# A change to a kernel

A Trainium2 kernel in raw Bass. Each change is traced through the code before it is run; then its result is given, and at the end why.

## The inputs

The reference program's inputs, by name, type and shape:

~~~text
L0_attn_x: float32 [16, 256, 128]
L0_attn_w_q: float32 [128, 1024]
L0_attn_w_k: float32 [128, 1024]
L0_attn_w_v: float32 [128, 2048]
L0_attn_w_a: float32 [128, 16]
L0_attn_w_b: float32 [128, 16]
L0_attn_w_g: float32 [128, 2048]
L0_attn_w_out: float32 [2048, 128]
L0_attn_A_log: float32 [16]
L0_attn_dt_bias: float32 [16]
L0_attn_conv_q: float32 [1024, 4]
L0_attn_conv_k: float32 [1024, 4]
L0_attn_conv_v: float32 [2048, 4]
L0_attn_norm_w: float32 [128]
L0_ffn_gate_w: float32 [8, 128]
L0_ffn_wg: float32 [8, 128, 176]
L0_ffn_wu: float32 [8, 128, 176]
L0_ffn_wd: float32 [8, 176, 128]
L0_ffn_swg: float32 [128, 352]
L0_ffn_swu: float32 [128, 352]
L0_ffn_swd: float32 [352, 128]
~~~

## The kernel

This version passes the check below. Parts that the changes do not touch are left out, as marked.

~~~python
from contextlib import ExitStack
import concourse.bass as bass
from concourse import mybir
F32 = mybir.dt.float32
I32 = mybir.dt.int32
ALU = mybir.AluOpType
ACT = mybir.ActivationFunctionType
AX_X = mybir.AxisListType.X
P = 128
HEADS = 16
DK = 64
DV = 128
TAPS = 4
TILES = 2
TOK = TILES * P
PAD = TAPS - 1
BLOCKS = 2 * HEADS * DK // P
QBLOCKS = BLOCKS // 2
GROUPS = 8
SUPERS = 4
HALF = P // 2
SUB = 16
SUBS = P // SUB
LEVELS = (16, 32)
EXPERTS = 8
INTER = 176
UNIT = 2 * INTER
CHUNKS = EXPERTS // 2 + 1
HID = CHUNKS * UNIT
RSQRT_MAGIC = float(0x5F3759DF)
LN_EPS = 1e-5
L2_EPS = 1e-6
RMS_EPS = 1e-5
Q_SCALE = DK ** -0.5
C_ID, C_LE, C_GT, C_YM = 0, 128, 256, 384
C_IND = C_YM + 64 * len(LEVELS)
C_SUB = C_IND + 4 * HEADS - 2
C_END = C_SUB + SUB * SUB
def build_layer(nc, x, w_q, w_k, w_v, w_a, w_b, w_g, w_out, A_log, dt_bias, conv_q, conv_k, conv_v,
                norm_w, gate_w, wg, wu, wd, swg, swu, swd, consts, out):
    batches = x.shape[0]
    with ExitStack() as ctx:
        def sb(name, shape, dt=F32):
            return ctx.enter_context(nc.sbuf_tensor(name, shape, dt))
        def sem(name):
            return ctx.enter_context(nc.semaphore(name))
# ... lines 47 to 67 left out
        qkT = sb("qkT", [P, BLOCKS, TOK])
        eb = sb("eb", [P, GROUPS, 4, P])
        nt = sb("nt", [P, GROUPS, 4, P])
        inverses = sb("inverses", [P, 2, SUPERS, 8, HALF])
        tinv = inverses[:, 0]
        winv = inverses[:, 1]
        ymid = sb("ymid", [P, SUPERS, 8, HALF])
        vr = sb("vr", [P, TILES, HEADS, DV])
        ysol = sb("ysol", [P, TILES, HEADS, DV])
        state = sb("state", [P, HEADS // 2, DV])
        ktok = sb("ktok", [P, HEADS, DK])
        kscale = sb("kscale", [P, HEADS])
        small = sb("small", [P, 26, 2 * 32])
# ... lines 81 to 99 left out
        hT = hTbuf[:, :]
        flat_state = state[:, :, :].rearrange("p j d -> p (j d)")
        flat_ktok = ktok[:, :, :].rearrange("p h d -> p (h d)")
        def sub_tile(t, i):
            return t[:, 512 * i:512 * (i + 1)].rearrange("p (q a b) -> p q a b", q=2, a=SUB)
        sub_n, sub_w = sub_tile(flat_state, 0), sub_tile(flat_state, 1)
        sub_t, sub_prod = sub_tile(flat_ktok, 0), flat_ktok[:, 512:1024]
        shape = (GROUPS * 4, SUBS, SUB, SUB)
        sub_in = nc.dram_tensor("sub_in", shape, F32, kind="Internal").ap()
        sub_out = nc.dram_tensor("sub_out", (2, *shape), F32, kind="Internal").ap()
        def by_partition(d):
            return d.rearrange("g b s t -> g (b s t)").rearrange("g (b n) -> (g b) n", b=4)\
                .rearrange("p (q s t) -> p q s t", q=2, s=SUB)
        def heads_of(g):
            q, par = (g % 4) // 2, g % 2
            return [8 * q + par + 2 * k for k in range(4)]
        def by_group(t, g):
            c, q, par = g // 4, (g % 4) // 2, g % 2
            v = t[:, c]
            v = v[:, 8 * q:8 * q + 8]
            if len(v.shape) == 3:
                return v.rearrange("p (k two) d -> p two k d", two=2)[:, par]
            return v.rearrange("p (k two) -> p two k", two=2)[:, par]
        def over_cols(v, n):
            return v.unsqueeze(2).broadcast_to([P, v.shape[1], n])
        def over_heads(v, n):
            return v.unsqueeze(1).broadcast_to([P, n, v.shape[1]])
        banks = [ctx.enter_context(nc.psum_tensor(f"bank{i}", [P, 512], F32)) for i in range(8)]
        units = [(k, c) for k in range(CHUNKS) for c in range(TILES)]
        UNITS_AHEAD = 3
        EARLY_DECAYS = 3
        def merges(experts):
            pairs = []
            for n in LEVELS:
                pairs += [[("Y", n, s), ("Y", n, s + 1)] for s in range(0, SUPERS, 2)]
                pairs += [[("TY", n, s), ("WY", n, s)] for s in range(SUPERS)]
            after = [[("vt", 0)], [("vt", 4)], [("v", 4)], [("vt", 1)], [("v", 5)], [("vt", 5)], [("v", 6)], [("qk_", 0)],
                     [("v", 7), ("vt", 2)], [("vt", 6), ("qk_", 1)], [("qk_", 2), ("qk_", 3)], [("ktok", 0), ("ktok", 1)]]
            order = [("v", i) for i in range(4)]
            if experts:
                order += [("up", 0)]
                for u in range(1, UNITS_AHEAD + 1):
                    order += [("weigh", u - 1)] + expert_steps(u)
            for i, (pair, extra) in enumerate(zip(pairs, after)):
                u = UNITS_AHEAD + 1 + i
                order += [pair[0]]
                if experts and u <= len(units):
                    order += [("weigh", u - 1)]
                order += [pair[1]]
                if experts:
                    order += expert_steps(u)
                order += extra
                if experts and u == len(units) + 2:
                    order += [("outputs",)]
            order += [("Y64", 0), ("qk_", 4), ("Y64", 1), ("Y64", 2), ("qk_", 5), ("Y64", 3), ("vt", 3)]
            order += [("W64", 0), ("vt", 7), ("W64", 1), ("qk_", 6), ("W64", 2), ("W64", 3), ("qk_", 7)]
            return order
        def expert_steps(u):
            out_ = []
            if u < len(units):
                out_ += [("up", u)]
            if 1 <= u <= len(units):
                out_ += [("flip", u - 1)]
            if 2 <= u < len(units) + 2:
                out_ += [("down", u - 2)]
            return out_
        def all_expert_steps():
            out_ = []
            for u in range(len(units) + 2):
                if 1 <= u <= len(units):
                    out_ += [("weigh", u - 1)]
                out_ += expert_steps(u)
            return out_
        vt_order = [i for what, i, *_ in merges(False) if what == "vt"]
        def banks_of(steps):
            out_ = []
            for what, *at in steps:
                if what == "up":
                    out_ += [("up1", *at), ("up2", *at)]
                elif what == "flip":
                    out_ += [("zT", *at)]
                elif what not in ("down", "weigh"):
                    out_ += [(what, *at)]
            return out_
        def fill_order(attention, experts):
            if not attention:
                return [("hT", 0), ("route", 0)] + [("down_", c) for c in range(TILES)] + banks_of(all_expert_steps())
            order = ([("hT", 0), ("route", 0)] if experts else []) + [("xT", 0), ("ab", 0)]
            order += [("qk", i) for i in range(4)]
            for i in range(4):
                order += [("gate", i), ("qk", 4 + i)]
            order += [("gam", 0), ("norms", 0)] + [("decay", g) for g in range(EARLY_DECAYS)]
            order += [("normsT", 0)] + [("decay", g) for g in range(EARLY_DECAYS, GROUPS)]
            order += [("kk", g) for g in range(GROUPS)]
            if experts:
                order += [("down_", c) for c in range(TILES)]
            order += banks_of(merges(experts))
            order += [("y", g) for g in range(4)] + [("gate", i) for i in range(4, GROUPS)] + [("state", q) for q in range(2)]
            order += [("ks", g) for g in range(4, 8)] + [("o", g) for g in range(4)]
            order += [("y", g) for g in range(4, 8)]
            order += [(k, g) for g in range(4, 8) for k in ("o", "qs")]
            order += [("oT", g) for g in range(4)] + [("attn", 0)]
            order += [("oT", g) for g in range(4, 8)] + [("attn", 1)]
            return order
        def assign(order):
            fill_at, before, last_in, turns, held = {}, {}, {}, [0] * 8, {}
            n = 0
            for key in order:
                if key[0] == "outputs":
                    held = {}
                    continue
                while n % 8 in held:
                    n += 1
                b = n % 8
                n += 1
                fill_at[key] = (b, turns[b])
                turns[b] += 1
                if b in last_in:
                    before[key] = last_in[b]
                last_in[b] = key
                if key[0] == "down_":
                    held[b] = key
            return fill_at, before
        fill_at, before = {}, {}
        bank_filled = [sem(f"bank_filled{i}") for i in range(8)]
        def bank(*key):
            return banks[fill_at[key][0]]
        def full(*key):
            return bank_filled[fill_at[key][0]]
        def await_fill(eng, *key):
            b, t = fill_at[key]
            eng.wait_ge(bank_filled[b], t + 1)
# ... lines 232 to 251 left out
        y_masked = sem("y_masked")
        p_ready = sem("p_ready")
        kscale_ready = sem("kscale_ready")
        ktok_ready = sem("ktok_ready")
        y64_ready = sem("y64_ready")
        full_ready = sem("full_ready")
# ... lines 258 to 283 left out
        route_exps = sem("route_exps")
        w_exp_ready = sem("w_exp_ready")
        sg_ready = sem("sg_ready")
        sgw_ready = sem("sgw_ready")
        z_ready = sem("z_ready")
        zT_ready = sem("zT_ready")
        out_ready = sem("out_ready")
        out_stored = sem("out_stored")
        dve_step = sem("dve_step")
        conv_step = sem("conv_step")
        norms_read = sem("norms_read")
        x2_done = sem("x2_done")
        zT_used = sem("zT_used")
        w_part = sem("w_part")
        loop_sems = bank_filled + [squares_ready, sums_ready,
            v_tap3, v_conv_step, v_conv_done, vT_ready, norm_copied, sub_stored, sub_loaded, sub_solved,
            inv_stored, inv_loaded, inv_zeroed, conv_step, norms_read, x2_done, zT_used, w_part, x_loaded, x_normed, xT_ready, ab_args, ab_exps, g_ready, tap3_done, conv_done, qk_ready, sq_ready,
            v_ready, gm_ready, gamma_ready, decay_ready, b_ready, bm_ready, B_ready, nt_ready,
            w_ready, t_ready, y_masked, p_ready, kscale_ready, ktok_ready, y64_ready, full_ready, r_ready, r1_ready,
            y_ready, state_ready, o_copied, o_ready, o_squares, sgate_ready, gated, oT_ready, x2_normed, hT_ready,
            route_args, route_exps, w_exp_ready, sg_ready, sgw_ready, z_ready, zT_ready, out_ready, out_stored,
            dve_step]
        weights_in = sem("weights_in")
        raw_in = sem("raw_in")
        prep_done = sem("prep_done")
        def level(n):
            return LEVELS.index(n)
        read_by = {
            "xT": lambda i: (xT_ready, 1), "ab": lambda i: (ab_args, 1), "qk": lambda i: (conv_done, i + 1),
            "v": lambda i: (v_conv_done, i + 1), "vt": lambda i: (v_ready, vt_order.index(i) + 1), "gam": lambda i: (gamma_ready, 1), "decay": lambda g: (decay_ready, g + 1),
            "norms": lambda i: (norm_copied, 1), "normsT": lambda i: (norms_read, 1), "kk": lambda g: (nt_ready, g + 1),
            "qk_": lambda g: (p_ready, g + 1), "ktok": lambda q: (ktok_ready, q + 1),
            "Y": lambda n, s: (y_masked, SUPERS * level(n) + s + 1),
            "TY": lambda n, s: (t_ready, SUPERS * level(n) + s + 1),
            "WY": lambda n, s: (w_ready, SUPERS * level(n) + s + 1),
            "Y64": lambda s: (y64_ready, s + 1), "W64": lambda s: (full_ready, s + 1),
            "y": lambda g: (y_ready, g + 1), "state": lambda q: (state_ready, q + 1), "o": lambda g: (o_copied, g + 1),
            "ks": lambda g: (r1_ready, g - 3), "qs": lambda g: (o_ready, g - 3), "gate": lambda i: (sgate_ready, i + 1),
            "oT": lambda g: (oT_ready, g + 1), "attn": lambda c: (x2_done, c + 1), "hT": lambda i: (hT_ready, 1),
            "route": lambda i: (route_args, 1), "down_": lambda c: (out_ready, c + 1),
            "up1": lambda u: (sg_ready, u + 1), "up2": lambda u: (z_ready, u + 1), "zT": lambda u: (zT_ready, u + 1),
        }
        def claim(pe, *key):
            if key in before:
                what, *at = before[key]
                pe.wait_ge(*read_by[what](*at))
        def sm(i, n=32):
            return small[:, i, 0:TILES * n].rearrange("p (c n) -> p c n", c=TILES)
        ab_arg, ab_exp, abt1, abt2, abt3, abt4 = (sm(i) for i in range(6))
        g_tok, beta_tok, m_tok, b_tok = (sm(6 + i, HEADS) for i in range(4))
        z_qk, rs_qk = sm(10), sm(11)
        gamma = small[:, 12, 0:HEADS]
        neg_gamma = small[:, 12, HEADS:2 * HEADS]
        o_ssq, o_fac, o_z = sm(13, HEADS), sm(14, HEADS), sm(15, HEADS)
        nw1, nw2 = small[:, 16, :], small[:, 17, :]
        rt = [sm(18 + i, EXPERTS) for i in range(7)]
        rtmax = small[:, 25, 0:2]
        rtsum = small[:, 25, 2:4]
        wexp = sb("wexp", [P, TILES, EXPERTS + 2])
        with nc.Block() as block:
            @block.sync
            def _(sp):
                loads = [
# ... lines 347 to 359 left out
                for k in range(CHUNKS):
                    src = flat_wd[UNIT * k:UNIT * (k + 1), :] if k < CHUNKS - 1 else swd
                    loads.append((w_down[:, k, 0:2, :], src[0:2 * P, :].rearrange("(j p) h -> p j h", p=P)))
                    loads.append((w_down[0:UNIT - 2 * P, k, 2, :], src[2 * P:UNIT, :]))
# ... lines 364 to 368 left out
            def _(act):
                raw = [
                    (w_o[:, :, :], w_out.rearrange("(h d) n -> d h n", d=DV)),
                    (norm_col[:, :], norm_w.rearrange("(d one) -> d one", one=1)),
                    (decay_row[:, :], A_log.partition_broadcast(P)),
                ]
                for dst, src in raw:
                    act.dma_start(dst, src).then_inc(raw_in, 16)
                act.wait_ge(raw_in, 16 * len(raw))
                nc.scalar.activation(decay_row[:, :], decay_row[:, :], ACT.Exp).then_inc(prep_done, 1)
            @block.vector
            def _(dve):
                nc.vector.memset(wexp[:, :, EXPERTS:EXPERTS + 2], 1.0)
                for e in range(EXPERTS):
                    nc.vector.memset(rank_row[:, e:e + 1], float(EXPERTS - e))
                dve.wait_ge(raw_in, 16 * 3)
                nc.vector.tensor_scalar(w_o[:, :, :], w_o[:, :, :], norm_col[:, 0:1], None, ALU.mult)
                dve.wait_ge(prep_done, 1)
                nc.vector.tensor_scalar(decay_row[:, :], decay_row[:, :], -1.0, None, ALU.mult)
        def turn_of(b_in, b_out):
# ... lines 389 to 395 left out
            def tiles_of_seq(t, b):
                at = slice(b, b + 1) if isinstance(b, int) else bass.ds(b, 1)
                return t[at, :, :].rearrange("o (c p) d -> p (o c) d", p=P)
            with nc.Block() as block:
                @block.sync
                def _(sp):
                    if attention:
                        sp.dma_start(xin[:, :, :], tiles_of_seq(x, b_in)).then_inc(x_loaded, 16)
                        sp.wait_ge(nt_ready, GROUPS)
                        n_rows = nt[:, :, :, :].rearrange("p g k t -> p (g k) t")
                        for k in range(SUBS):
# ... lines 407 to 427 left out
                def _(pe):
                    T = nc.tensor
                    def mm(o, l, r, start=True, stop=True):
                        return T.matmul(o, l, r, start=start, stop=stop)
                    def experts_input():
                        claim(pe, "hT", 0)
                        pe.wait_ge(x2_normed, 1)
                        for c in range(TILES):
                            last = T.transpose(bank("hT", 0)[:, c * P:(c + 1) * P], xn2[:, c, :], ident)
                        last.then_inc(full("hT", 0), 1)
                        claim(pe, "route", 0)
                        pe.wait_ge(hT_ready, 1)
                        for c in range(TILES):
                            last = mm(bank("route", 0)[:, EXPERTS * c:EXPERTS * (c + 1)], hT[:, c * P:(c + 1) * P], w_route[:, :])
                        last.then_inc(full("route", 0), 1)
                    def up(u):
                        k, c = units[u]
                        for what, w in (("up1", w_up1), ("up2", w_up2)):
                            claim(pe, what, u)
                            mm(bank(what, u)[:, 0:UNIT], hT[:, c * P:(c + 1) * P],
                               w[:, UNIT * k:UNIT * (k + 1)]).then_inc(full(what, u), 1)
                    def flip(u):
                        k, c = units[u]
                        claim(pe, "zT", u)
                        pe.wait_ge(z_ready, u + 1)
                        for j in range(3):
                            w = min(P, UNIT - j * P)
                            last = T.transpose(bank("zT", u)[0:w, j * P:(j + 1) * P], zf[u % 2][:, j * P:j * P + w], ident)
                        last.then_inc(full("zT", u), 1)
                    def down(u):
                        k, c = units[u]
                        pe.wait_ge(zT_ready, u + 1)
                        for j in range(3):
                            w = min(P, UNIT - j * P)
                            last = mm(bank("down_", c)[:, 0:P], zT[u % 2][0:w, j * P:(j + 1) * P], w_down[0:w, k, j, :],
                                      start=(k == 0 and j == 0), stop=(k == CHUNKS - 1 and j == 2))
                        if k == CHUNKS - 1:
                            last.then_inc(full("down_", c), 1)
                        else:
                            last.then_inc(zT_used, 1)
                    fill = {"up": up, "flip": flip, "down": down}
                    if not attention:
                        experts_input()
# ... lines 471 to 488 left out
                    def project(what, i, w):
                        claim(pe, what, i)
                        for j in range(2):
                            last = mm(bank(what, i)[:, TOK * j:TOK * (j + 1)], w[:, (2 * i + j) * P:(2 * i + j + 1) * P], xT[:, :])
                        last.then_inc(full(what, i), 1)
                    def fill_gate(i):
                        c, n = i // 4, i % 4
                        claim(pe, "gate", i)
                        mm(bank("gate", i)[:, :], xT[:, c * P:(c + 1) * P],
                           w_gate[:, 512 * n:512 * (n + 1)]).then_inc(full("gate", i), 1)
                    for i in range(4):
                        project("qk", i, w_qk)
                    for i in range(4):
                        fill_gate(i)
                        project("qk", 4 + i, w_qk)
                    def decays(g):
                        claim(pe, "decay", g)
                        pe.wait_ge(gm_ready, g + 1)
                        mm(bank("decay", g)[:, :], gt_mask, gm[g % 2].rearrange("p h t -> p (h t)")).then_inc(full("decay", g), 1)
# ... lines 508 to 524 left out
                    last.then_inc(full("normsT", 0), 1)
                    for g in range(EARLY_DECAYS, GROUPS):
                        decays(g)
                    def head_T(h, c, block0):
                        po = DK * (h % 2)
                        return qkT[po:po + DK, block0 + h // 2, c * P:(c + 1) * P]
                    for g in range(GROUPS):
                        claim(pe, "kk", g)
                        pe.wait_ge(qk_ready, BLOCKS // 2)
# ... lines 534 to 540 left out
                    def fill_v(i):
                        project("v", i, w_val)
                    def fill_qk(g):
                        claim(pe, "qk_", g)
                        for k, h in enumerate(heads_of(g)):
                            last = mm(bank("qk_", g)[:, k * P:(k + 1) * P], head_T(h, g // 4, QBLOCKS), head_T(h, g // 4, 0))
                        last.then_inc(full("qk_", g), 1)
                    def fill_ktok(q):
                        claim(pe, "ktok", q)
                        for j in range(4):
                            last = T.transpose(bank("ktok", q)[:, j * P:(j + 1) * P], qkT[:, QBLOCKS + 4 * q + j, 0:P], ident)
                        last.then_inc(full("ktok", q), 1)
                    def fill_vt(i):
                        c, n = i // 4, i % 4
                        claim(pe, "vt", i)
                        pe.wait_ge(vT_ready, 2 * n + 2)
                        for k in range(4):
                            last = T.transpose(bank("vt", i)[:, k * P:(k + 1) * P], vT[:, 4 * n + k, c * P:(c + 1) * P], ident)
                        last.then_inc(full("vt", i), 1)
                    def fill_Y(n, s):
                        claim(pe, "Y", n, s)
                        if level(n) == 0:
                            pe.wait_ge(inv_loaded, 16 * SUBS)
                        else:
                            pe.wait_ge(t_ready, SUPERS * (level(n) - 1) + s + 1)
                        for i in range(8):
                            for lo in (0, HALF):
                                r = slice(lo, lo + HALF)
                                last = mm(bank("Y", n, s)[r, HALF * i:HALF * (i + 1)],
                                          nt[r, 2 * s + i // 4, i % 4, lo:lo + HALF], tinv[r, s, i, :])
                        last.then_inc(full("Y", n, s), 1)
                    def fill_TY(n, s):
                        claim(pe, "TY", n, s)
                        pe.wait_ge(y_masked, SUPERS * level(n) + s + 1)
                        if level(n):
                            pe.wait_ge(w_ready, SUPERS * (level(n) - 1) + s + 1)
                        for i in range(8):
                            for lo in (0, HALF):
                                r = slice(lo, lo + HALF)
                                last = mm(bank("TY", n, s)[r, HALF * i:HALF * (i + 1)], winv[r, s, i, :], ymid[r, s, i, :])
                        last.then_inc(full("TY", n, s), 1)
                    def fill_WY(n, s):
                        claim(pe, "WY", n, s)
                        for i in range(8):
                            for lo in (0, HALF):
                                r = slice(lo, lo + HALF)
                                last = mm(bank("WY", n, s)[r, HALF * i:HALF * (i + 1)], ymid[r, s, i, :], winv[r, s, i, :])
                        last.then_inc(full("WY", n, s), 1)
                    hi, lo_ = slice(HALF, P), slice(0, HALF)
                    done = SUPERS * (len(LEVELS) - 1)
                    def fill_Y64(s):
                        claim(pe, "Y64", s)
                        pe.wait_ge(t_ready, done + s + 1)
                        for i in range(8):
                            last = mm(bank("Y64", s)[hi, HALF * i:HALF * (i + 1)], nt[lo_, 2 * s + i // 4, i % 4, hi], tinv[lo_, s, i, :])
                        last.then_inc(full("Y64", s), 1)
                    def fill_W64(s):
                        claim(pe, "W64", s)
                        pe.wait_ge(y64_ready, s + 1)
                        pe.wait_ge(w_ready, done + s + 1)
                        for i in range(8):
                            last = mm(bank("W64", s)[lo_, HALF * i:HALF * (i + 1)], ymid[hi, s, i, :], nt[hi, 2 * s + i // 4, i % 4, hi])
                        last.then_inc(full("W64", s), 1)
                    fill.update({"v": fill_v, "vt": fill_vt, "Y": fill_Y, "TY": fill_TY, "WY": fill_WY, "Y64": fill_Y64,
                                 "W64": fill_W64, "ktok": fill_ktok, "qk_": fill_qk})
                    for what, *at in merges(experts):
                        if what in fill:
                            fill[what](*at)
                    def solve(g):
                        c, q = g // 4, (g % 4) // 2
                        claim(pe, "y", g)
                        pe.wait_ge(full_ready, g // 2 + 1)
                        if c == 0:
                            pe.wait_ge(r_ready, max(vt_order.index(2 * q), vt_order.index(2 * q + 1)) + 1)
                        else:
                            pe.wait_ge(r1_ready, g - 3)
                        for k, h in enumerate(heads_of(g)):
                            last = mm(bank("y", g)[:, k * P:(k + 1) * P], nt[:, g, k, :], vr[:, c, h, :])
                        last.then_inc(full("y", g), 1)
                    def attend(g):
                        claim(pe, "o", g)
                        pe.wait_ge(p_ready, g + 1)
                        pe.wait_ge(y_ready, g + 1)
                        for k, h in enumerate(heads_of(g)):
                            last = mm(bank("o", g)[:, k * P:(k + 1) * P], eb[:, g, k, :], ysol[:, g // 4, h, :])
                        last.then_inc(full("o", g), 1)
                    def read_state(what, g, block0):
                        claim(pe, what, g)
                        pe.wait_ge(state_ready, (g - 4) // 2 + 1)
                        for k, h in enumerate(heads_of(g)):
                            po = DK * (h % 2)
                            last = mm(bank(what, g)[:, k * P:(k + 1) * P], head_T(h, 1, block0), state[po:po + DK, h // 2, :])
                        last.then_inc(full(what, g), 1)
                    for g in range(4):
                        solve(g)
                    for i in range(4, GROUPS):
                        fill_gate(i)
                    for q in range(2):
                        claim(pe, "state", q)
                        pe.wait_ge(ktok_ready, q + 1)
                        pe.wait_ge(y_ready, 2 * q + 2)
                        for h in range(8 * q, 8 * q + 8):
                            po, j = DK * (h % 2), (h % 8) // 2
                            last = mm(bank("state", q)[po:po + DK, j * DV:(j + 1) * DV], ktok[:, h, :], ysol[:, 0, h, :])
                        last.then_inc(full("state", q), 1)
                    for g in range(4, 8):
                        read_state("ks", g, QBLOCKS)
                    for g in range(4):
                        attend(g)
                    for g in range(4, 8):
                        solve(g)
                    for g in range(4, 8):
                        attend(g)
                        read_state("qs", g, 0)
                    for c in range(TILES):
                        for g in range(4 * c, 4 * c + 4):
                            claim(pe, "oT", g)
                            pe.wait_ge(gated, g + 1)
                            for k, h in enumerate(heads_of(g)):
                                last = T.transpose(bank("oT", g)[:, k * P:(k + 1) * P], vr[:, c, h, :], ident)
                            last.then_inc(full("oT", g), 1)
                        claim(pe, "attn", c)
                        for g in range(4 * c, 4 * c + 4):
                            pe.wait_ge(oT_ready, g + 1)
                            for k, h in enumerate(heads_of(g)):
                                last = mm(bank("attn", c)[:, 0:P], oT[:, g, k, :], w_o[:, h, :],
                                          start=(g % 4 == 0 and k == 0), stop=(g % 4 == 3 and k == 3))
                        last.then_inc(full("attn", c), 1)
                @block.scalar
                def _(act):
                    A = nc.scalar
                    def copy_hT():
                        await_fill(act, "hT", 0)
                        A.activation(hT, bank("hT", 0)[:, 0:TOK], ACT.Copy).then_inc(hT_ready, 1)
                    def route_exp():
                        act.wait_ge(route_args, 1)
                        A.activation(rt[1], rt[0], ACT.Exp).then_inc(route_exps, 1)
                    def silu_up(u):
                        await_fill(act, "up1", u)
                        if u >= 2:
                            await_fill(act, "zT", u - 2)
                        A.activation(zf[u % 2], bank("up1", u)[:, 0:UNIT], ACT.Silu).then_inc(sg_ready, 1)
                    def copy_zT(u):
                        await_fill(act, "zT", u)
                        if u >= 2:
                            act.wait_ge(zT_used, u - 1)
                        A.activation(zT[u % 2][:, 0:2 * P], bank("zT", u)[:, 0:2 * P], ACT.Copy)
                        w = UNIT - 2 * P
                        A.activation(zT[u % 2][0:w, 2 * P:3 * P], bank("zT", u)[0:w, 2 * P:3 * P],
                                     ACT.Copy).then_inc(zT_ready, 1)
                    if not attention:
                        copy_hT()
                        route_exp()
                        for what, *at in all_expert_steps():
                            if what == "up":
                                silu_up(*at)
                            elif what == "flip":
                                copy_zT(*at)
                        return
# ... lines 700 to 705 left out
                    def newest_tap(what, i, dst, first_block, done):
                        await_fill(act, what, i)
                        for j in range(2):
                            last = A.activation(dst[:, 2 * i + j, :], bank(what, i)[:, TOK * j:TOK * (j + 1)], ACT.Copy,
                                                scale=taps[:, first_block + 2 * i + j, TAPS - 1:TAPS])
                        last.then_inc(done, 1)
                    def silu_gate(i):
                        c, n = i // 4, i % 4
                        await_fill(act, "gate", i)
                        A.activation(sgate[:, c, 4 * n:4 * n + 4, :].rearrange("p h d -> p (h d)"), bank("gate", i)[:, :],
                                     ACT.Silu).then_inc(sgate_ready, 1)
                    def silu_qk(i):
                        act.wait_ge(conv_done, i + 1)
                        v = qkT[:, 2 * i:2 * i + 2, :]
                        A.activation(v, v, ACT.Silu).then_inc(qk_ready, 1)
                        act.wait_ge(qk_ready, i + 1)
                        A.activation(sq[:, 2 * i:2 * i + 2, :], v, ACT.Square).then_inc(sq_ready, 1)
                    for i in range(4):
                        newest_tap("qk", i, qkT, 0, tap3_done)
                    for i in range(4):
                        silu_gate(i)
                        newest_tap("qk", 4 + i, qkT, 0, tap3_done)
                        silu_qk(i)
                    for i in range(4, GROUPS):
                        silu_qk(i)
                    def decay_exp(g):
                        await_fill(act, "decay", g)
                        A.activation(eb[:, g, :, :].rearrange("p k t -> p (k t)"), bank("decay", g)[:, :],
                                     ACT.Exp).then_inc(decay_ready, 1)
                    await_fill(act, "norms", 0)
                    A.activation(norm_rows[:, :], bank("norms", 0)[0:2 * HEADS, 0:TOK], ACT.Copy).then_inc(norm_copied, 1)
                    await_fill(act, "gam", 0)
                    A.activation(gamma, bank("gam", 0)[:, 0:HEADS], ACT.Exp).then_inc(gamma_ready, 1)
                    for g in range(GROUPS):
                        decay_exp(g)
                    if experts:
                        route_exp()
                    def silu_v(i):
                        act.wait_ge(v_conv_done, i + 1)
                        v = vT[:, 2 * i:2 * i + 2, :]
                        A.activation(v, v, ACT.Silu).then_inc(vT_ready, 1)
                    silus = 0
                    for what, *at in merges(experts):
                        if what == "v":
                            i, = at
                            newest_tap("v", i, vT, BLOCKS, v_tap3)
                            if i >= 4:
                                silu_v(silus)
                                silus += 1
                        elif what == "up":
                            silu_up(*at)
                        elif what == "flip":
                            copy_zT(*at)
                        elif what == "vt":
                            c, n = at[0] // 4, at[0] % 4
                            while silus < 2 * n + 2:
                                silu_v(silus)
                                silus += 1
                            await_fill(act, "vt", *at)
                            A.activation(vr[:, c, 4 * n:4 * n + 4, :].rearrange("p h d -> p (h d)"), bank("vt", *at)[:, :],
                                         ACT.Copy).then_inc(v_ready, 1)
                        elif what == "Y64":
                            s, = at
                            await_fill(act, "Y64", s)
                            A.activation(ymid[HALF:P, s, :, :].rearrange("p i t -> p (i t)"), bank("Y64", s)[HALF:P, :],
                                         ACT.Copy).then_inc(y64_ready, 1)
                        elif what == "W64":
                            s, = at
                            await_fill(act, "W64", s)
                            A.activation(nt[0:HALF, 2 * s:2 * s + 2, :, HALF:P].rearrange("p a k t -> p (a k) t"),
                                         bank("W64", s)[0:HALF, :].rearrange("p (i t) -> p i t", i=8),
                                         ACT.Copy).then_inc(full_ready, 1)
                    def copy_y(g):
                        await_fill(act, "y", g)
                        A.activation(by_group(ysol, g), bank("y", g)[:, :].rearrange("p (k d) -> p k d", k=4),
                                     ACT.Copy).then_inc(y_ready, 1)
                    def copy_o(g):
                        await_fill(act, "o", g)
                        A.activation(by_group(vr, g), bank("o", g)[:, :].rearrange("p (k d) -> p k d", k=4),
                                     ACT.Copy).then_inc(o_copied, 1)
                    def squares(g):
                        scratch = tinv[:, g % 4].rearrange("p i t -> p (i t)")
                        for k, h in enumerate(heads_of(g)):
                            last = A.activation(scratch[:, k * DV:(k + 1) * DV], vr[:, g // 4, h, :], ACT.Square,
                                                accum_out=o_ssq[:, g // 4, h:h + 1])
                        last.then_inc(o_squares, 1)
                    for g in range(4):
                        copy_y(g)
                    for i in range(4, GROUPS):
                        silu_gate(i)
                    for q in range(2):
                        await_fill(act, "state", q)
                        A.activation(state[:, 4 * q:4 * q + 4, :].rearrange("p j d -> p (j d)"), bank("state", q)[:, :],
                                     ACT.Copy).then_inc(state_ready, 1)
                    for g in range(4):
                        copy_o(g)
                    for g in range(4, 8):
                        copy_y(g)
                    for g in range(4, 8):
                        copy_o(g)
                    def copy_oT(g):
                        await_fill(act, "oT", g)
                        A.activation(oT[:, g, :, :].rearrange("p k t -> p (k t)"), bank("oT", g)[:, :],
                                     ACT.Copy).then_inc(oT_ready, 1)
                    for g in range(4, 8):
                        act.wait_ge(o_ready, g - 3)
                        squares(g)
                    for g in range(GROUPS):
                        copy_oT(g)
                @block.vector
                def _(dve):
                    V = nc.vector
                    steps = [0]
                    def link(ins):
                        steps[0] += 1
                        ins.then_inc(dve_step, 1)
                        dve.wait_ge(dve_step, steps[0])
                    def rsqrt(y, z, tmp):
                        link(V.tensor_scalar(tmp.bitcast(I32), z.bitcast(I32), 1, None, ALU.logical_shift_right))
                        link(V.tensor_scalar(y.bitcast(I32), tmp.bitcast(I32), -1.0, RSQRT_MAGIC, ALU.mult, ALU.add))
                        for _ in range(3):
                            link(V.tensor_tensor(tmp, y, y, ALU.mult))
                            link(V.scalar_tensor_tensor(out=tmp, in0=tmp, scalar=-0.5, in1=z, op0=ALU.mult, op1=ALU.mult))
                            link(V.scalar_tensor_tensor(out=y, in0=tmp, scalar=1.5, in1=y, op0=ALU.add, op1=ALU.mult))
# ... lines 830 to 845 left out
                    def row_max(dst, src):
                        link(V.tensor_reduce(out=dst, in_=src, axis=AX_X, op=ALU.max))
                    def row_sum(dst, src):
                        link(V.tensor_reduce(out=dst, in_=src, axis=AX_X, op=ALU.add))
                    def route_logits():
                        await_fill(dve, "route", 0)
                        logits = bank("route", 0)[:, 0:TILES * EXPERTS].rearrange("p (c e) -> p c e", c=TILES)
                        row_max(rtmax, logits)
                        V.tensor_tensor(rt[0], logits, over_cols(rtmax, EXPERTS), ALU.subtract).then_inc(route_args, 1)
# ... lines 855 to 859 left out
                        def pick(dst, scores):
                            row_max(rtmax, scores)
                            link(V.tensor_tensor(dst, scores, over_cols(rtmax, EXPERTS), ALU.is_equal))
                            link(V.tensor_tensor(dst, dst, over_heads(rank_row[:, :], TILES), ALU.mult))
                            row_max(rtmax, dst)
                            link(V.tensor_tensor(dst, dst, over_cols(rtmax, EXPERTS), ALU.is_equal))
# ... lines 866 to 874 left out
                    def expert_unit(u):
                        await_fill(dve, "up2", u)
                        dve.wait_ge(sgw_ready, u + 1)
                        V.tensor_tensor(zf[u % 2], bank("up2", u)[:, 0:UNIT], zf[u % 2], ALU.mult).then_inc(z_ready, 1)
                    def expert_outputs():
                        for c in range(TILES):
                            await_fill(dve, "down_", c)
                            V.tensor_tensor(xn2[:, c, :], bank("down_", c)[:, 0:P], x2[:, c, :], ALU.add).then_inc(out_ready, 1)
# ... lines 883 to 901 left out
                    def conv(what, i, dst, first_block, tap3, step, done):
                        await_fill(dve, what, i)
                        dve.wait_ge(tap3, i + 1)
                        for d in range(1, TAPS):
                            for j in range(2):
# ... lines 907 to 913 left out
                                if d == TAPS - 1 and j == 1:
                                    ins.then_inc(done, 1)
                                else:
                                    ins.then_inc(step, 1)
                    def conv_qk(i):
                        conv("qk", i, qkT, 0, tap3_done, conv_step, conv_done)
                    def conv_v(i):
                        conv("v", i, vT, BLOCKS, v_tap3, v_conv_step, v_conv_done)
# ... lines 922 to 956 left out
                    link(V.tensor_scalar(neg_gamma, gamma, -1.0, None, ALU.mult))
                    for g in range(GROUPS):
                        dve.wait_ge(decay_ready, g + 1)
                        dve.wait_ge(bm_ready, g + 1)
# ... lines 961 to 986 left out
                    def as_halves(t):
                        return t.rearrange("p (i t) -> p i t", i=8)
                    def weigh_qk(g):
                        dve.wait_ge(kscale_ready, 4)
                        await_fill(dve, "qk_", g)
                        V.tensor_tensor(eb[:, g], bank("qk_", g)[:, :].rearrange("p (k t) -> p k t", k=4), eb[:, g],
                                        ALU.mult).then_inc(p_ready, 1)
                    for what, *at in merges(experts):
                        if what == "v":
                            if at[0] > 0:
                                conv_v(*at)
                        elif what == "qk_":
                            weigh_qk(*at)
                        elif what == "weigh":
                            expert_unit(*at)
                        elif what == "outputs":
                            expert_outputs()
                        elif what == "ktok":
                            q, = at
                            dve.wait_ge(inv_stored, 32)
                            await_fill(dve, "ktok", q)
                            V.tensor_tensor(ktok[:, 8 * q:8 * q + 8, :], bank("ktok", q)[:, :].rearrange("p (h d) -> p h d", h=8),
                                            over_cols(kscale[:, 8 * q:8 * q + 8], DK), ALU.mult).then_inc(ktok_ready, 1)
                        elif what == "Y":
                            n, s = at
                            mask = con[:, C_YM + HALF * level(n):C_YM + HALF * (level(n) + 1)]
                            await_fill(dve, "Y", n, s)
                            V.tensor_tensor(ymid[:, s], as_halves(bank("Y", n, s)[:, :]), over_heads(mask, 8),
                                            ALU.mult).then_inc(y_masked, 1)
                        elif what == "TY":
                            n, s = at
                            await_fill(dve, "TY", n, s)
                            V.tensor_tensor(tinv[:, s], as_halves(bank("TY", n, s)[:, :]), tinv[:, s], ALU.add)\
                                .then_inc(t_ready, 1)
                        elif what == "WY":
                            n, s = at
                            await_fill(dve, "WY", n, s)
                            if n < LEVELS[-1]:
                                V.tensor_tensor(winv[:, s], as_halves(bank("WY", n, s)[:, :]), winv[:, s], ALU.add)\
                                    .then_inc(w_ready, 1)
                            else:
                                for lo in (0, HALF):
                                    r = slice(lo, lo + HALF)
# ... lines 1030 to 1033 left out
                    for g in range(4, 8):
                        await_fill(dve, "ks", g)
                        dve.wait_ge(r_ready, GROUPS)
                        for k, h in enumerate(heads_of(g)):
                            last = V.scalar_tensor_tensor(out=vr[:, 1, h, :], in0=bank("ks", g)[:, k * P:(k + 1) * P],
# ... lines 1039 to 1045 left out
                    def factors(c):
                        if c == 0:
                            dve.wait_ge(sums_ready, 4)
                        else:
                            dve.wait_ge(o_squares, 4)
                        a = rs_qk[:, c, 0:HEADS]
                        z, f = o_z[:, c, :], o_fac[:, c, :]
                        link(V.tensor_tensor(z, a, a, ALU.mult))
                        link(V.tensor_tensor(z, z, o_ssq[:, c, :], ALU.mult))
                        link(V.tensor_scalar(z, z, 1.0 / DV, RMS_EPS, ALU.mult, ALU.add))
                        rsqrt(f, z, nw2[:, 0:HEADS])
                        link(V.tensor_tensor(f, f, a, ALU.mult))
                    def gate(g):
                        c, q = g // 4, (g % 4) // 2
                        dve.wait_ge(sgate_ready, 4 * c + 2 * q + 2)
                        for h in heads_of(g):
                            last = V.scalar_tensor_tensor(out=vr[:, c, h, :], in0=vr[:, c, h, :], scalar=o_fac[:, c, h:h + 1],
                                                          in1=sgate[:, c, h, :], op0=ALU.mult, op1=ALU.mult)
                        last.then_inc(gated, 1)
                    factors(0)
                    for g in range(4):
                        gate(g)
                    for g in range(4, 8):
                        await_fill(dve, "qs", g)
# ... lines 1070 to 1076 left out
                    for g in range(4, 8):
                        gate(g)
                    if experts:
                        dve.wait_ge(out_ready, TILES)
# ... lines 1081 to 1084 left out
                def _(pool):
                    G = nc.gpsimd
                    def expert_units():
                        pool.wait_ge(w_exp_ready, 1)
                        for u, (k, c) in enumerate(units):
                            pool.wait_ge(sg_ready, u + 1)
                            z = zf[u % 2].rearrange("p (e i) -> p e i", e=2)
                            G.tensor_tensor(z, z, over_cols(wexp[:, c, 2 * k:2 * k + 2], INTER), ALU.mult).then_inc(sgw_ready, 1)
# ... lines 1093 to 1096 left out
                    def keep_later(g):
                        if g >= 2:
                            await_fill(pool, "decay", g - 2)
                        G.tensor_tensor(gm[g % 2], over_heads(le_mask, 4), over_cols(by_group(g_tok, g), P),
                                        ALU.mult).then_inc(gm_ready, 1)
                    pool.wait_ge(g_ready, 1)
                    for g in range(GROUPS):
                        keep_later(g)
                    pool.wait_ge(b_ready, 1)
                    for g in range(GROUPS):
                        if g >= 2:
                            pool.wait_ge(B_ready, g - 1)
# ... lines 1109 to 1131 left out
def layout_constants():
    import numpy as np
    i = np.arange(P)[:, None]
    j = np.arange(P)[None, :]
    r, t = np.arange(P)[:, None] % HALF, np.arange(HALF)[None, :]
    parts = [i == j, i <= j, i > j]
    for n in LEVELS:
        parts.append((r // (2 * n) == t // (2 * n)) & (r // n % 2 == 1) & (t // n % 2 == 0))
    at = np.arange(4 * HEADS - 2)[None, :]
    parts.append(at == 2 * HEADS - 2 + i // HALF)
    parts.append((np.arange(SUB * SUB) % (SUB + 1) == 0)[None, :])
    return np.ascontiguousarray(np.concatenate([np.broadcast_to(p, (P, p.shape[1])) for p in parts], axis=1).astype(np.float32))
_INS = ["L0_attn_x", "L0_attn_w_q", "L0_attn_w_k", "L0_attn_w_v", "L0_attn_w_a", "L0_attn_w_b", "L0_attn_w_g",
# ... lines 1145 to 1147 left out
def kernel(**inputs):
    import numpy as np
    import concourse.bacc as bacc
    from concourse.bass_utils import run_bass_kernel_spmd
    nc = bacc.Bacc("TRN2", target_bir_lowering=False, num_devices=1)
    arrays, args = {}, []
    for name in _INS:
        a = np.ascontiguousarray(inputs[name])
        arrays[f"in_{name}"] = a
        args.append(nc.dram_tensor(f"in_{name}", a.shape, mybir.dt.from_np(a.dtype), kind="ExternalInput").ap())
    arrays["in_consts"] = layout_constants()
    args.append(nc.dram_tensor("in_consts", (P, C_END), F32, kind="ExternalInput").ap())
    args.append(nc.dram_tensor("out_x", inputs["L0_attn_x"].shape, F32, kind="ExternalOutput").ap())
# ... lines 1161 to 1164 left out
~~~

## The check

Each version is built for the chip and then run in the instruction-level simulator with its race detector on. The run must end, and the outputs must be finite and agree with the reference within bounds. A version can fail by a data race, a semaphore race, a deadlock, NaN or inf, wrong values, a read of memory that it has not written, or a refusal by the build. The simulator fills memory that was never written with NaN and refuses most reads of bytes that still belong to an earlier tile. The race detector takes semaphore waits and drains, with what follows from them, as order. Queue order serves between TensorE's matmuls and transposes, except in the row-tile case below; on another engine it does not order a compute instruction's write after an earlier compute instruction's read, whatever the distance. It also counts as data races, when nothing orders them, two engines on one PSUM bank and 32-partition quadrant, reads included; two matmuls from different row tiles of one tiling mode into one bank and quadrant; and two Pool instructions in which different Q7 cores both read or both write the same 16 partitions, the cores being counted from each operand's start partition. A wait on an engine's compute instruction covers its earlier compute instructions. Most reads of SBUF or PSUM bytes last written under another tensor's name are refused, padding included.

## Change 1, to the kernel above

~~~diff
--- before.py
+++ after.py
@@ -133,13 +133,15 @@
             for n in LEVELS:
                 pairs += [[("Y", n, s), ("Y", n, s + 1)] for s in range(0, SUPERS, 2)]
                 pairs += [[("TY", n, s), ("WY", n, s)] for s in range(SUPERS)]
-            after = [[("vt", 0)], [("vt", 4)], [("v", 4)], [("vt", 1)], [("v", 5)], [("vt", 5)], [("v", 6)], [("qk_", 0)],
-                     [("v", 7), ("vt", 2)], [("vt", 6), ("qk_", 1)], [("qk_", 2), ("qk_", 3)], [("ktok", 0), ("ktok", 1)]]
-            order = [("v", i) for i in range(4)]
+            after = [[("vt", 0)], [("vt", 4)], [("v", 4)], [("vt", 1)], [("v", 5)], [("vt", 5), ("qk_", 4)], [("v", 6), ("qk_", 5)],
+                     [("qk_", 6), ("qk_", 7)], [("v", 7), ("vt", 2)], [("vt", 6), ("qk_", 0)], [("qk_", 1), ("ktok", 0)],
+                     [("ktok", 1)]]
             if experts:
-                order += [("up", 0)]
-                for u in range(1, UNITS_AHEAD + 1):
-                    order += [("weigh", u - 1)] + expert_steps(u)
+                order = [("v", 0), ("up", 0), ("v", 1)] + expert_steps(1)[:1] + [("weigh", 0)] + expert_steps(1)[1:]
+                for u in range(2, UNITS_AHEAD + 1):
+                    order += [("v", u), ("weigh", u - 1)] + expert_steps(u)
+            else:
+                order = [("v", i) for i in range(4)]
             for i, (pair, extra) in enumerate(zip(pairs, after)):
                 u = UNITS_AHEAD + 1 + i
                 order += [pair[0]]
@@ -151,8 +153,8 @@
                 order += extra
                 if experts and u == len(units) + 2:
                     order += [("outputs",)]
-            order += [("Y64", 0), ("qk_", 4), ("Y64", 1), ("Y64", 2), ("qk_", 5), ("Y64", 3), ("vt", 3)]
-            order += [("W64", 0), ("vt", 7), ("W64", 1), ("qk_", 6), ("W64", 2), ("W64", 3), ("qk_", 7)]
+            order += [("Y64", s) for s in range(SUPERS)] + [("gate", 4), ("vt", 3), ("gate", 5), ("qk_", 2), ("vt", 7)]
+            order += [("W64", 0), ("gate", 6), ("W64", 1), ("W64", 2), ("gate", 7), ("W64", 3), ("qk_", 3)]
             return order
         def expert_steps(u):
             out_ = []
@@ -194,7 +196,7 @@
             if experts:
                 order += [("down_", c) for c in range(TILES)]
             order += banks_of(merges(experts))
-            order += [("y", g) for g in range(4)] + [("gate", i) for i in range(4, GROUPS)] + [("state", q) for q in range(2)]
+            order += [("y", g) for g in range(4)] + [("state", q) for q in range(2)]
             order += [("ks", g) for g in range(4, 8)] + [("o", g) for g in range(4)]
             order += [("y", g) for g in range(4, 8)]
             order += [(k, g) for g in range(4, 8) for k in ("o", "qs")]
@@ -602,7 +604,7 @@
                             last = mm(bank("W64", s)[lo_, HALF * i:HALF * (i + 1)], ymid[hi, s, i, :], nt[hi, 2 * s + i // 4, i % 4, hi])
                         last.then_inc(full("W64", s), 1)
                     fill.update({"v": fill_v, "vt": fill_vt, "Y": fill_Y, "TY": fill_TY, "WY": fill_WY, "Y64": fill_Y64,
-                                 "W64": fill_W64, "ktok": fill_ktok, "qk_": fill_qk})
+                                 "W64": fill_W64, "ktok": fill_ktok, "qk_": fill_qk, "gate": fill_gate})
                     for what, *at in merges(experts):
                         if what in fill:
                             fill[what](*at)
@@ -633,8 +635,6 @@
                         last.then_inc(full(what, g), 1)
                     for g in range(4):
                         solve(g)
-                    for i in range(4, GROUPS):
-                        fill_gate(i)
                     for q in range(2):
                         claim(pe, "state", q)
                         pe.wait_ge(ktok_ready, q + 1)
@@ -752,6 +752,8 @@
                             if i >= 4:
                                 silu_v(silus)
                                 silus += 1
+                        elif what == "gate":
+                            silu_gate(*at)
                         elif what == "up":
                             silu_up(*at)
                         elif what == "flip":
@@ -791,8 +793,6 @@
                         last.then_inc(o_squares, 1)
                     for g in range(4):
                         copy_y(g)
-                    for i in range(4, GROUPS):
-                        silu_gate(i)
                     for q in range(2):
                         await_fill(act, "state", q)
                         A.activation(state[:, 4 * q:4 * q + 4, :].rearrange("p j d -> p (j d)"), bank("state", q)[:, :],
~~~

### Trace

1. Hunks in the diff's order.
   - `merges`, `after`: the `qk_` fills are permuted, and `ktok` 0 and 1 are split over two slots.
   - `merges`, prefix: with experts, `v` 0..3 are interleaved with `up`, `weigh`, `flip` and `down` of the first units.
   - `merges`, tail: `Y64` 0..3 run together, and `gate` 4..7 enter. The remaining `qk_` entries there are 2 and 3.
   - `fill_order`: `gate` 4..7 leave the place after `y` 0..3, so every later bank number may shift.
   - TensorE: `fill` gains `"gate": fill_gate`, and the separate gate loop goes.
   - ScalarE: a `gate` branch calls `silu_gate`, and its separate loop goes.
   - Among the semaphores touched through these orders: `p_ready`, `sgate_ready`, `ktok_ready`, `bank_filled`, `z_ready`, `sg_ready`.

2. Is each key filled once? The new `after` list has `qk_` 4, 5, 6, 7, 0 and 1, but also `("ktok", 0)` and `("ktok", 1)`. The tail has `qk_` 2 and 3. That makes eight distinct groups in the order 4, 5, 6, 7, 0, 1, 2, 3. The `pairs` list has 2 × (2 + 4) = 12 entries and `after` has 12, so `zip` drops nothing. The `vt` entries are 0, 4, 1, 5, 2, 6, 3, 7, and `vt_order` is derived from `merges(False)`. Counts close.

3. Prefix with experts: `v0, up0, v1, up1, weigh0, flip0`, then `v2, weigh1, up2, flip1, down0`, then `v3, weigh2, up3, flip2, down1`. Can `flip(0)` starve? It waits `z_ready` 1, which `expert_unit(0)` supplies after `conv_v(1)`. That conv needs fill `v1` and `v_tap3` 2, both earlier on TensorE and ScalarE. `zT` 0 falls, with two banks held by `down_`, into the bank of `v` 0 and waits `v_conv_done` 1. The merge loop skips `conv_v(0)`, and the place where it is called is among the lines left out; conv is partly left out too. The printed lines show no new cycle here.

4. Gate move. `fill_gate` and `silu_gate` are defined before their merge loops. The order on both engines is 4, 5, 6, 7 after 0..3, so `"gate": ... (sgate_ready, i + 1)` still names the right increment. `banks_of` passes `("gate", i)` through its last branch, and the old list entry is removed, so `fill_at` has one entry for each gate. `sgate` rows written are those of chunk 1 as before, and the DVE reader `gate(g)` waits `4 * c + 2 * q + 2`. This closes.

5. `qk_` counting. The table says `"qk_": lambda g: (p_ready, g + 1)`, and each `weigh_qk(g)` gives one increment. Does value g + 1 still mean that group g was read? The weigh order is now 4, 5, 6, 7, 0, 1, 2, 3. Group 4 is read at value 1, while its successor in the bank waits for 5. Group 0 is read at value 5, while its successor waits for 1. The diff does not touch the table, unlike `vt`, whose entry uses `vt_order.index(i) + 1`. Both a wait that is too long and one that is too short follow.

6. Too long, in a turn with attention and no experts. Nothing is held, since no `down_` key is in that order, so a key and the one eight places later share a bank. After `("qk_", 4)` the order is:
   - Y(32,0) 1, Y(32,1) 2, v6 3, qk_5 4
   - Y(32,2) 5, Y(32,3) 6, qk_6 7, qk_7 8

   So `before[("qk_", 7)]` is `("qk_", 4)`, and `fill_qk(7)` begins with `claim`, which executes `pe.wait_ge(p_ready, 5)`.

7. Who can raise `p_ready` to 5? Only `weigh_qk` does, on DVE, in merge order. Groups 4, 5 and 6 are filled before `fill_qk(7)`, so the value can reach 3. The fourth increment is `weigh_qk(7)`, which first does `await_fill(dve, "qk_", 7)`. That fill is the TensorE instruction held behind the wait. The fifth, `weigh_qk(0)`, stands later still on both engines. TensorE waits for DVE and DVE for TensorE, and no other increment of `p_ready` is printed.

8. The turn with both attention and experts, for comparison. Here `CHUNKS` = 5 and `TILES` = 2, so there are 10 units. The two `down_` banks stay in `held` until `("outputs",)`, which comes at u = 12, that is i = 8, leaving six rotating banks. `("qk_", 4)` is placed at i = 5. After it:
   - i = 6 (u = 10): Y(32,0) 1, Y(32,1) 2, zT9 3, v6 4, qk_5 5
   - i = 7: Y(32,2) 6

   Thus `fill_Y(32, 2)` inherits group 4's bank and also waits `p_ready` 5. Only groups 4 and 5 have been filled, so at most 2 is reached. DVE stands at `await_fill(dve, "Y", 32, 2)` before any further weigh. The same cycle forms one fill earlier.

9. Could the earlier passing order have satisfied these counts? It ran 0, 1, 2, ..., 7, for which g + 1 is exact. The disagreement is produced by the permutation alone.

10. Too short: `attend(0)` waits `p_ready` 1, now met by `weigh_qk(4)`, while it reads `eb[:, 0]` written by the fifth weigh. Is the read unordered? Its wait `y_ready` 1 and the later bank claims may order it indirectly. The merge stops first, so the question has no bearing on the first failure.

11. `weigh_qk(4)` itself: it waits `kscale_ready` 4 and its bank fill, and the printed earlier DVE loop waits `decay_ready` g + 1 for all eight groups. The `eb` operand is therefore written, and no race is met ahead of the stall. `ktok` 0 and 1 keep their order and `inv_stored` wait. The new matmul and activation calls are unchanged bodies with legal operands, so no build rule about operands is at stake.

12. Weighing. The stall of steps 7 and 8 is certain on every schedule, because it depends only on static counts. It arises in either kind of attention turn. The stale-count question of step 10 comes later and is never reached. The forecast is a deadlock, with TensorE stopped on `p_ready` 5 and DVE stopped on the next bank fill.

Verdict before the run: it deadlocks (chance of passing: 2 in 100).

### Result

The version deadlocked.

~~~text
DeadlockException: Deadlock detected!
simulate(): machine quiescent with 45 timeline(s) still parked — deadlock:
  core 0 I-1336: parked on SemWait { wait: SyncWait { sync_type: semaphore, id: 102, ant_name: Some("bank_filled2"), wait_mode: sem_ge_imm, wait_value: Some(9), wait_reg: None }, receive_overhead_ns: 8 }
  core 0 I-1896: parked on SemWait { wait: SyncWait { sync_type: semaphore, id: 107, ant_name: Some("bank_filled7"), wait_mode: sem_ge_imm, wait_value: Some(8), wait_reg: None }, receive_overhead_ns: 7 }
[cut]
~~~

## Trying a fix

Steps 5 to 7 found this fault. Counting the order without experts, qk_ 7 is the eighth fill of bank 7: I-1896's bank_filled7 at 9 - 1 = 8 fits weigh_qk(7). The value 9 for bank_filled2 in I-1336 fits v 7. The remaining message is cut. A repair must count p_ready by weigh order, in attend too.

~~~diff
--- before.py
+++ after.py
@@ -174,4 +174,5 @@
             return out_
         vt_order = [i for what, i, *_ in merges(False) if what == "vt"]
+        qk_order = [i for what, i, *_ in merges(False) if what == "qk_"]
         def banks_of(steps):
             out_ = []
@@ -315,5 +316,5 @@
             "v": lambda i: (v_conv_done, i + 1), "vt": lambda i: (v_ready, vt_order.index(i) + 1), "gam": lambda i: (gamma_ready, 1), "decay": lambda g: (decay_ready, g + 1),
             "norms": lambda i: (norm_copied, 1), "normsT": lambda i: (norms_read, 1), "kk": lambda g: (nt_ready, g + 1),
-            "qk_": lambda g: (p_ready, g + 1), "ktok": lambda q: (ktok_ready, q + 1),
+            "qk_": lambda g: (p_ready, qk_order.index(g) + 1), "ktok": lambda q: (ktok_ready, q + 1),
             "Y": lambda n, s: (y_masked, SUPERS * level(n) + s + 1),
             "TY": lambda n, s: (t_ready, SUPERS * level(n) + s + 1),
@@ -622,5 +623,5 @@
                     def attend(g):
                         claim(pe, "o", g)
-                        pe.wait_ge(p_ready, g + 1)
+                        pe.wait_ge(p_ready, qk_order.index(g) + 1)
                         pe.wait_ge(y_ready, g + 1)
                         for k, h in enumerate(heads_of(g)):
~~~

With the counts taken from the weigh order, the claim of qk_ 7 waits for value 1 and that of Y(32, 2) likewise, both raised by weigh_qk(4), which stands earlier on DVE. In attend, groups 0 to 3 wait for 5 to 8 and groups 4 to 7 for 1 to 4. The order of groups is the same with and without experts. What remains is a second fault behind the stall, such as a use of p_ready or sgate among the left-out lines. Chance of passing: 85 in 100.

The patched version passed the check.

The run confirms that the `p_ready` stall is gone; the patched version was not run on a chip. The table line cures the fault and gives up no part of the change. "A repair must count p_ready by weigh order, in attend too" is too strong: the claim of `ks` 5, ahead of `attend(0)`, takes over from `qk_` 3 and waits for 8. No run tested that line alone. The "9 - 1" for `bank_filled7` has no counterpart in the code: `await_fill` adds 1 to the turn, and the eighth fill has turn 7, which gives 8.

## Why change 1 failed

The rule comes from the code: a wait on a counting semaphore needs a count that can be reached without anything that stands behind that wait. For `p_ready`, the count that shows a group weighed is its place in the weigh order.

The old order, 0 to 7, made `g + 1` equal to that place, and this alone protected the claim.

The same waits would hang a chip too. The Trainium skill's page on debugging hangs lists an unsatisfiable set of semaphore waits as a cause.

The trace in hindsight. The forecast was right, and steps 5 to 7 decided it. Step 8 recounts too, with six rotating banks and `Y(32, 2)` sixth after `qk_` 4, but no run showed that turn stalling. Its last sentence is false: `Y(32, 2)` stands three fills ahead of `qk_` 7, not one, with `Y(32, 3)` and `qk_` 6 between them. Step 3 leaned on left-out lines for `conv_v(0)`, and no outcome rested on it.

Step 10 left open whether bank claims order the reads of `attend`. With the table mended they do. `qk_` 3 is the last fill of the merges, and the eighth after it is `ks` 5: four `y`, two `state`, then `ks` 4 and 5. Its claim waits for `p_ready` 8 before any `attend`. The new count in `attend` makes the wait name its own group but is not what removes the stall.

To carry over. When a change permutes the order in which a shared counting semaphore is incremented, recompute every wait that turns an item's index into a count, both in the bank-claim table and at direct consumers such as `attend`. A stale count may stand only where it can still be reached and the order is already given, by it or otherwise.
